# A change to a kernel

A Trainium2 kernel in raw Bass for eight cores. Each change is traced through the code before it is run; then its result is given, and at the end why.

## The inputs

From the reference program:

~~~python
kernel_name = 'mk_sandwich_d1_jaxref_1024_9f56c7'
def setup_inputs(seed: int = 0):
    np.random.seed(seed)
    _w = jnp.asarray
    def _L0_attn_setup():
        import jax, jax.numpy as jnp
        import numpy as np
        EPS = 1e-06
        def _phi(x):
            return jax.nn.elu(x) + 1.0
        key = jax.random.key(seed)
        k1, k2, k3, k4, k5 = jax.random.split(key, 5)
        B, S, H, Dh = (4, 4096, 16, 64)
        E = H * Dh
        query = jax.random.normal(k1, (B, S, E), dtype=jnp.float32)
        scale = 1.0 / np.sqrt(Dh)
        Wq = jax.random.normal(k2, (H, Dh, Dh), dtype=jnp.float32) * scale
        Wk = jax.random.normal(k3, (H, Dh, Dh), dtype=jnp.float32) * scale
        Wv = jax.random.normal(k4, (H, Dh, Dh), dtype=jnp.float32) * scale
        Wo = jax.random.normal(k5, (E, E), dtype=jnp.float32) * (1.0 / np.sqrt(E))
        return {'query': query, 'Wq': Wq, 'Wk': Wk, 'Wv': Wv, 'Wo': Wo}
    _L0_attn_in = _L0_attn_setup()
    def _L0_ffn_setup():
        import jax, jax.numpy as jnp
        import numpy as np
        D_MODEL = 1024
        key = jax.random.key(seed)
        k_x, k_w, k_a1, k_a2 = jax.random.split(key, 4)
        x = jax.random.normal(k_x, (4, 2048, D_MODEL), dtype=jnp.float32)
        weight = jax.random.normal(k_w, (D_MODEL, D_MODEL), dtype=jnp.float32) * 0.02
        aux_weight1 = jax.random.normal(k_a1, (D_MODEL, D_MODEL), dtype=jnp.float32) * 0.02
        aux_weight2 = jax.random.normal(k_a2, (D_MODEL, D_MODEL), dtype=jnp.float32) * 0.02
        bias = jnp.zeros((D_MODEL,), dtype=jnp.float32)
        return {'x': x, 'weight': weight, 'aux_weight1': aux_weight1, 'aux_weight2': aux_weight2, 'bias': bias}
    _L0_ffn_in = _L0_ffn_setup()
    _d = {
        "L0_attn_query": _L0_attn_in["query"],
        "L0_attn_Wq": _L0_attn_in["Wq"],
        "L0_attn_Wk": _L0_attn_in["Wk"],
        "L0_attn_Wv": _L0_attn_in["Wv"],
        "L0_attn_Wo": _L0_attn_in["Wo"],
        "L0_ffn_weight": _L0_ffn_in["weight"],
        "L0_ffn_aux_weight1": _L0_ffn_in["aux_weight1"],
        "L0_ffn_aux_weight2": _L0_ffn_in["aux_weight2"],
        "L0_ffn_bias": _L0_ffn_in["bias"],
    }
    _x0 = _d["L0_attn_query"]
    _d["L0_attn_query"] = jax.random.normal(jax.random.fold_in(jax.random.key(seed), 1), (16, 2048, 1024), dtype=_x0.dtype)
    del _x0
    return _d
~~~

## The kernel

This version passes the check below.

~~~python
import numpy as np
import concourse.bass as bass
import concourse.mybir as mybir
from concourse.bass_utils import run_bass_kernel_spmd
from contextlib import ExitStack
F32 = mybir.dt.float32
BF16 = mybir.dt.bfloat16
AF = mybir.ActivationFunctionType
ALU = mybir.AluOpType
D = 1024
NCH = 8
NCORES = 8
SEQ_PER_CORE = 2
SEQLEN = 2048
NT = SEQLEN // 128
NG = SEQ_PER_CORE * NT
ROWS = SEQ_PER_CORE * SEQLEN
EPS_LN = 1e-5
EPS_ATTN = 1e-6
ALPHA = 0.125
XNW = 132
GW = 74
B0 = 24
SLOTS = B0 + NG + 3
FIRST_Q = 8
FIRST_P = 16
NSTAGE = 2 * NCH
def k_tile(T):
    if 0 <= T < B0 + 4:
        return T
    return T - 4 if B0 + 8 <= T < B0 + 12 else None
def q_at(T):
    if 5 <= T < 17:
        return T - 5
    return T - 16 if 28 <= T < 48 else None
def den_at(T):
    s = T - B0
    if T == 17:
        return 0
    if s == 13:
        return 4
    return s // 4 + 1 if s >= 0 and s % 4 == 0 and s <= 24 and s != 12 else None
def b_tile(T):
    return T - B0 if B0 <= T < B0 + NG else None
def build_nc():
    nc = bass.Bass("TRN2", target_bir_lowering=False)
    x_d = nc.dram_tensor("x", [ROWS, D], F32, kind="ExternalInput").ap()
    wq_d = nc.dram_tensor("wq", [128, D], F32, kind="ExternalInput").ap()
    wk_d = nc.dram_tensor("wk", [128, D], F32, kind="ExternalInput").ap()
    wv_d = nc.dram_tensor("wv", [128, D], F32, kind="ExternalInput").ap()
    wo_d = nc.dram_tensor("wo", [D, D], F32, kind="ExternalInput").ap()
    wt_d = nc.dram_tensor("wt", [D, D], F32, kind="ExternalInput").ap()
    a1_d = nc.dram_tensor("a1", [D, D], F32, kind="ExternalInput").ap()
    a2_d = nc.dram_tensor("a2", [D, D], F32, kind="ExternalInput").ap()
    bias_d = nc.dram_tensor("bias", [1, D], F32, kind="ExternalInput").ap()
    eye_d = nc.dram_tensor("eye", [128, 128], F32, kind="ExternalInput").ap()
    y_d = nc.dram_tensor("y", [ROWS, D], F32, kind="ExternalOutput").ap()
    rden_d = nc.dram_tensor("rden_scratch", [NG // 4, 16, 512], BF16).ap()
    A = nc.alloc_sbuf_tensor
    wq_b = A("wq_b", [128, D], BF16)
    wk_b = A("wk_b", [128, D], BF16)
    wv_b = A("wv_b", [128, D], BF16)
    eye_b = A("eye_b", [128, 128], BF16)
    xnt = A("xnt", [128, NCH * SEQLEN], BF16)
    big_wt = A("big_wt", [128, NCH * D], BF16)
    big_a1 = A("big_a1", [128, NCH * D], BF16)
    wo_b = A("wo_b", [128, NCH * D], BF16)
    big_aq = A("big_aq", [128, 2 * NCH * D], BF16)
    first = A("first", [128, 3 * 2 * D + 2 * NCH * XNW], BF16)
    a2_b = big_aq[:, 0:NCH * D]
    q_b = big_aq[:, NCH * D:2 * NCH * D]
    p_b = big_wt
    kv_b = [big_a1[:], first[:, 0:NCH * D]]
    late = big_aq.bitcast(F32)
    x1_b = [late[:, i * D:(i + 1) * D] for i in range(5)]
    t_b = [late[:, (5 + i) * D:(6 + i) * D] for i in range(2)]
    xn2_b = [big_aq[:, (14 + i) * D:(15 + i) * D] for i in range(2)]
    xn2t_b = [A(f"xn2t_b{i}", [128, D], BF16) for i in range(2)]
    xa_b = [first.bitcast(F32)[:, i * D:(i + 1) * D] for i in range(3)]
    xn_b = [first[:, 6 * D + i * NCH * XNW:6 * D + (i + 1) * NCH * XNW] for i in range(2)]
    xn_b.append(A("xn_b2", [128, NCH * XNW], BF16)[:])
    xb_b = [A(f"xb_b{i}", [128, D], F32) for i in range(3)]
    ex_b = [A(f"ex_b{i}", [128, D], BF16) for i in range(2)]
    exq_b = [A(f"exq_b{i}", [128, D], BF16) for i in range(2)]
    kf_b = [A(f"kf_b{i}", [128, D], BF16) for i in range(2)]
    qf_b = [A(f"qf_b{i}", [128, NCH * 512], BF16) for i in range(3)]
    rdbc_b = A("rdbc_b", [128, NCH * 512], BF16)
    junk_b = A("junk_b", [128, D], BF16)
    bias_b = xb_b[NSTAGE % 3]
    den_s = A("den_s", [16, 512], F32)
    den_r = A("den_r", [128, 64], F32)
    rden_r = A("rden_r", [128, 64], BF16)
    gblk_b = A("gblk_b", [128, NCH * 128], BF16)
    gt_b = A("gt_b", [128, NCH * 128], BF16)
    zblk_b = A("zblk_b", [128, NCH * 16], BF16)
    pw_s = A("pw_s", [128, 1], F32)
    epsa_s = A("epsa_s", [128, 1], F32)
    nm1_s = A("nm1_s", [128, NG], F32)
    bn_s = [A(f"bn_s{i}", [128, 12], F32) for i in range(2)]
    ag_s = [A(f"ag_s{i}", [128, 2], F32) for i in range(2)]
    sw_s = [A(f"sw_s{i}", [128, 1], F32) for i in range(2)]
    nw_s = [A(f"nw_s{i}", [128, 1], F32) for i in range(2)]
    ve_s = A("ve_s", [128, 4], F32)
    r1_s = [A(f"r1_s{i}", [128, 1], F32) for i in range(2)]
    ss_s = [A(f"ss_s{i}", [128, 4], F32) for i in range(2)]
    r2_s = [A(f"r2_s{i}", [128, 1], F32) for i in range(2)]
    r3_s = [A(f"r3_s{i}", [128, 1], F32) for i in range(2)]
    mb3_s = [A(f"mb3_s{i}", [128, 1], F32) for i in range(2)]
    nm4_s = [A(f"nm4_s{i}", [128, 1], F32) for i in range(2)]
    r4_s = [A(f"r4_s{i}", [128, 1], F32) for i in range(2)]
    mb4_s = [A(f"mb4_s{i}", [128, 1], F32) for i in range(2)]
    PS_K = nc.alloc_psum_tensor("PS_K", [128, D], F32)
    PS_G = nc.alloc_psum_tensor("PS_G", [128, D], F32)
    PS_A = nc.alloc_psum_tensor("PS_A", [128, D], F32)
    PS_H = nc.alloc_psum_tensor("PS_H", [128, D], F32)
    ps_t = [PS_A[:, i * 512:(i + 1) * 512].bitcast(BF16) for i in range(2)]
    ps_gt = [ps_t[0], PS_G[:, 0:512].bitcast(BF16)]
    ps_kv = [PS_A, PS_G]
    def ps_den(b):
        return (PS_A if b == 0 else PS_H)[0:16, 512:1024]
    xnt3 = xnt.rearrange("p (c n) -> p c n", c=NCH)
    def chunk(buf, c, n=128):
        return buf[:, c * n:(c + 1) * n]
    def rows(g):
        return slice(g * 128, (g + 1) * 128)
    with ExitStack() as st:
        def sem(name):
            return st.enter_context(nc.semaphore(name))
        s_xa = [sem(f"xa_loaded{i}") for i in range(3)]
        s_xb = [sem(f"xb_loaded{i}") for i in range(3)]
        s_out = [sem(f"out_stored{i}") for i in range(5)]
        s_w = {n: sem(f"loaded_{n}") for n in ("eye", "wk", "wq", "wv", "a1", "a2")}
        s_ta = [sem(f"xn_transposed{i}") for i in range(2)]
        s_t2 = [sem(f"xn2_transposed{i}") for i in range(2)]
        s_den = sem("den_spread")
        s_rden = sem("rden_stored")
        s_rdbc = sem("rden_broadcast")
        g_const = sem("pool_const")
        g_s = sem("pool_small")
        g_xn = sem("pool_xn")
        g_w = sem("pool_weight_centred")
        g_r2 = sem("pool_r2")
        g_xn2 = sem("pool_xn2")
        g_m4 = sem("pool_m4")
        g_r4 = sem("pool_r4")
        g_x1 = sem("pool_x1_shifted")
        v_const = sem("dve_const")
        v_bn = sem("dve_bn")
        v_ag = sem("dve_ag")
        v_kf = sem("dve_kf")
        v_gz = sem("dve_gz")
        v_q = sem("dve_q_piece")
        v_p = sem("dve_p_piece")
        v_kv = sem("dve_kv_half")
        v_qf = sem("dve_qf")
        v_rd = sem("dve_rden")
        v_q2 = sem("dve_qf_scaled")
        v_x1 = sem("dve_x1")
        v_y = sem("dve_y")
        a_xt = sem("act_xnt")
        a_sw = sem("act_weight_sums")
        a_rk = sem("act_relu_k")
        a_ex = sem("act_exp_k")
        a_rl = sem("act_relu_q")
        a_eq = sem("act_exp_q")
        a_gt = sem("act_gt")
        a_kvt = sem("act_kvt")
        a_kv = sem("act_kv_half")
        a_den = sem("act_den")
        a_s2 = sem("act_ss2")
        a_s3 = sem("act_ss3")
        a_t = sem("act_tanh")
        a_s4 = sem("act_ss4")
        p_t1 = sem("pe_t1")
        p_k = sem("pe_k")
        p_g = sem("pe_g")
        p_gt = sem("pe_gt")
        p_kvt = sem("pe_kvt")
        p_qp = sem("pe_q_piece")
        p_pp = sem("pe_p_piece")
        p_kv = sem("pe_kv_half")
        p_q = sem("pe_q")
        p_d = sem("pe_den")
        p_a = sem("pe_a")
        p_h = sem("pe_h")
        st.enter_context(nc.allow_low_precision(
            "deliberate bf16 matmul-operand casts; fp32 accumulation and elementwise math"))
        st.enter_context(nc.allow_non_contiguous_dma("broadcasts and small spreads"))
        block = st.enter_context(nc.Block())
        def xb_index(g):
            return NSTAGE + 1 + g
        def wait_xb(e, n):
            e.wait_ge(s_xb[n % 3], 16 * (n // 3 + 1))
        def wait_xa(e, g):
            e.wait_ge(s_xa[g % 3], 16 * (g // 3 + 1))
        @block.sync
        def _(e):
            def load_a(g):
                if g >= 3:
                    e.wait_ge(g_xn, g - 2)
                e.dma_start(out=xa_b[g % 3], in_=x_d[rows(g), :]).then_inc(s_xa[g % 3], 16)
            def stage(n):
                if n >= 3:
                    e.wait_ge(g_w, n - 2)
                src = wt_d if n < NCH else wo_d
                e.dma_start(out=xb_b[n % 3][:], in_=src[rows(n % NCH), :]).then_inc(s_xb[n % 3], 16)
            def load_bias():
                e.wait_ge(g_w, NSTAGE - 2)
                e.dma_start(out=bias_b[:], in_=bias_d.broadcast_to([128, D])
                            ).then_inc(s_xb[NSTAGE % 3], 16)
            def load_b(g):
                n = xb_index(g)
                if g < 2:
                    e.wait_ge(g_w, n - 2)
                elif g == 2:
                    e.wait_ge(v_p, NCH)
                else:
                    e.wait_ge(v_x1, g - 2)
                e.dma_start(out=xb_b[n % 3][:], in_=x_d[rows(g), :]).then_inc(s_xb[n % 3], 16)
            def turn_a(g):
                t = g % NT
                e.wait_ge(g_xn, g + 1)
                e.wait_ge(p_q, t // 4 * 4 + 4)
                e.wait_ge(p_k, t + 1 if t < 2 else g - 1)
                for c in range(NCH):
                    e.dma_start_transpose(
                        out=xnt[:, c * SEQLEN + t * 128:c * SEQLEN + (t + 1) * 128],
                        in_=xn_b[g % 3][:, c * XNW + 2:c * XNW + 130]).then_inc(s_ta[g % 2], 16)
            def turn2(g):
                j = g % 2
                e.wait_ge(g_xn2, g + 1)
                if g >= 2:
                    e.wait_ge(p_h, g - 1)
                e.dma_start_transpose(out=xn2t_b[j].rearrange("p (c n) -> p c n", c=NCH),
                                      in_=xn2_b[j]).then_inc(s_t2[j], 16)
            def spread(b):
                e.wait_ge(a_den, b + 1)
                if b:
                    e.wait_ge(v_rd, b)
                e.dma_start(out=den_r[:], in_=den_s.rearrange("h (a b) -> h a b", b=64)
                            ).then_inc(s_den, 16)
            def broadcast(b):
                e.wait_ge(v_rd, b + 1)
                e.dma_start(out=rden_d[b].rearrange("h (a b) -> (h a) b", b=64), in_=rden_r[:]
                            ).then_inc(s_rden, 16)
                e.wait_ge(s_rden, 16 * (b + 1))
                if b:
                    e.wait_ge(v_q2, 4 * b)
                src = rden_d[b].rearrange("(c two) n -> two c n", two=2)
                for k in range(2):
                    e.dma_start(
                        out=rdbc_b[64 * k:64 * (k + 1), :].rearrange("p (c n) -> p c n", c=NCH),
                        in_=src[k:k + 1].broadcast_to([64, NCH, 512])).then_inc(s_rdbc, 16)
            def store(g):
                e.wait_ge(v_y, g + 1)
                e.dma_start(out=y_d[rows(g), :], in_=x1_b[g % 5]).then_inc(s_out[g % 5], 16)
            for i in range(3):
                load_a(i)
                stage(i)
            for T in range(-1, SLOTS):
                s = T - B0
                if b_tile(T - 1) is not None:
                    turn2(s - 1)
                u = k_tile(T + 1)
                if u is not None:
                    if u >= NT:
                        turn_a(u)
                    if u + 3 < NG:
                        load_a(u + 3)
                if 3 <= T + 3 < NSTAGE:
                    stage(T + 3)
                if T == NSTAGE - 2:
                    load_bias()
                if T in (NSTAGE, NSTAGE + 1):
                    load_b(T - NSTAGE)
                if T == B0 - 1:
                    load_b(2)
                b = den_at(T - 1)
                if b is not None:
                    broadcast(b)
                if s >= 0 and s + 3 < NG:
                    load_b(s + 3)
                b = den_at(T)
                if b is not None:
                    spread(b)
                if b_tile(T - 3) is not None:
                    store(s - 3)
            for i in range(5):
                e.wait_ge(s_out[i], 16 * ((NG - i + 4) // 5))
        @block.gpsimd
        def _(e):
            n_small = [0]
            def small(inst):
                inst.then_inc(g_s, 1)
                n_small[0] += 1
            def settle():
                e.wait_ge(g_s, n_small[0])
            def load(name, dst, src):
                e.dma_start(out=dst, in_=src).then_inc(s_w[name], 16)
            def big(name, dst, src):
                load(name, dst.rearrange("p (c n) -> p c n", c=NCH),
                     src.rearrange("(c p) n -> p c n", p=128))
            def rstd(k, dst, var, scale):
                ve = ve_s[:, k:k + 1]
                small(e.tensor_scalar(ve, var, scale, float(EPS_LN), ALU.mult, ALU.add))
                settle()
                return e.tensor_tensor(dst, ve, pw_s[:], ALU.pow)
            def norm1(g):
                j = g % 2
                e.wait_ge(v_ag, g + 1)
                small(rstd(0, r1_s[j][:], ag_s[j][:, 1:2], 1.0))
                small(e.tensor_scalar(nm1_s[:, g:g + 1], ag_s[j][:, 0:1], -1.0, 0.0,
                                      ALU.mult, ALU.add))
                settle()
                wait_xa(e, g)
                if g >= 3:
                    e.wait_ge(p_g, g - 2)
                xo = xn_b[g % 3].rearrange("p (c n) -> p c n", n=XNW)
                e.tensor_scalar(xo[:, :, 2:130], xa_b[g % 3].rearrange("p (c n) -> p c n", n=128),
                                nm1_s[:, g:g + 1], r1_s[j][:], ALU.add, ALU.mult).then_inc(g_xn, 1)
            def centre(n):
                j = n % 2
                e.wait_ge(a_sw, n + 1)
                small(e.tensor_scalar(nw_s[j][:], sw_s[j][:], -1.0 / D, 0.0, ALU.mult, ALU.add))
                settle()
                wait_xb(e, n)
                dst = big_wt if n < NCH else wo_b
                e.tensor_scalar(chunk(dst, n % NCH, D), xb_b[n % 3][:], nw_s[j][:], 1.0,
                                ALU.add, ALU.mult).then_inc(g_w, 1)
            def mean4(g):
                j = g % 2
                e.wait_ge(a_t, g + 1)
                if g >= 2:
                    e.wait_ge(a_s4, g - 1)
                e.tensor_scalar(nm4_s[j][:], ss_s[j][:, 2:3], -1.0 / D, 0.0,
                                ALU.mult, ALU.add).then_inc(g_m4, 1)
            def rstd4(g):
                j = g % 2
                e.wait_ge(a_s4, g + 1)
                if g >= 2:
                    e.wait_ge(v_y, g - 1)
                rstd(3, r4_s[j][:], ss_s[j][:, 3:4], 1.0 / D).then_inc(g_r4, 1)
            def shift4(g):
                j = g % 2
                e.wait_ge(g_r4, g + 1)
                e.wait_ge(g_m4, g + 1)
                small(e.tensor_scalar(mb4_s[j][:], nm4_s[j][:], r4_s[j][:], 0.0,
                                      ALU.mult, ALU.add))
                settle()
                e.wait_ge(a_s3, g + 1)
                e.wait_ge(g_xn2, g + 1)
                e.tensor_scalar(x1_b[g % 5], x1_b[g % 5], mb4_s[j][:], 1.0,
                                ALU.add, ALU.mult).then_inc(g_x1, 1)
            def rstd2(g):
                j = g % 2
                e.wait_ge(a_s2, g + 1)
                if g >= 2:
                    e.wait_ge(v_x1, g - 1)
                if g:
                    e.wait_ge(g_r2, g)
                rstd(1, r2_s[j][:], ss_s[j][:, 0:1], 1.0 / D).then_inc(g_r2, 1)
            def norm3(g):
                j = g % 2
                e.wait_ge(a_s3, g + 1)
                small(rstd(2, r3_s[j][:], ss_s[j][:, 1:2], 1.0 / D))
                settle()
                small(e.tensor_scalar(mb3_s[j][:], nm1_s[:, g:g + 1], r3_s[j][:], float(ALPHA),
                                      ALU.mult, ALU.add))
                settle()
                if g >= 2:
                    e.wait_ge(s_t2[j], 16 * (g // 2))
                e.tensor_scalar(xn2_b[j], x1_b[g % 5], r3_s[j][:], mb3_s[j][:],
                                ALU.mult, ALU.add).then_inc(g_xn2, 1)
            load("eye", eye_b[:], eye_d)
            load("wk", wk_b[:], wk_d)
            e.memset(pw_s[:], -0.5).then_inc(g_const, 1)
            for i in range(3):
                xo = xn_b[i].rearrange("p (c n) -> p c n", n=XNW)
                e.memset(xo[:, :, 0:2], 1.0).then_inc(g_const, 1)
                e.memset(xo[:, :, 130:132], 1.0).then_inc(g_const, 1)
            big("a1", big_a1, a1_d)
            load("wq", wq_b[:], wq_d)
            load("wv", wv_b[:], wv_d)
            big("a2", a2_b, a2_d)
            e.wait_ge(g_const, 7)
            norm1(0)
            for T in range(SLOTS):
                s = T - B0
                if b_tile(T - 3) is not None:
                    mean4(s - 3)
                if k_tile(T + 1) is not None:
                    norm1(k_tile(T + 1))
                if T < NSTAGE:
                    centre(T)
                if b_tile(T - 3) is not None:
                    rstd4(s - 3)
                if b_tile(T) is not None:
                    rstd2(s)
                if b_tile(T - 3) is not None:
                    shift4(s - 3)
                if b_tile(T) is not None:
                    norm3(s)
        @block.tensor
        def _(e):
            def mm(out, lhsT, rhs, start, stop):
                return e.matmul(out, lhsT, rhs, start=start, stop=stop, skip_group_check=True)
            k_free = [None]
            def t1(g):
                e.wait_ge(g_xn, g + 1)
                if g >= 2:
                    e.wait_ge(a_xt, g - 1)
                for c in range(NCH):
                    i = e.transpose(chunk(ps_t[g % 2], c), xn_b[g % 3][:, c * XNW + 2:c * XNW + 130],
                                    eye_b[:])
                i.then_inc(p_t1, 1)
            def k_feat(g):
                t = g % NT
                if g < NT:
                    e.wait_ge(a_xt, g + 1)
                else:
                    e.wait_ge(s_ta[g % 2], 16 * NCH * (t // 2 + 1))
                if k_free[0]:
                    e.wait_ge(*k_free[0])
                for c in range(NCH):
                    i = mm(chunk(PS_K, c), xnt[:, c * SEQLEN + t * 128:c * SEQLEN + (t + 1) * 128],
                           chunk(wk_b, c), True, True)
                i.then_inc(p_k, 1)
                k_free[0] = (a_ex, g + 1)
            def gram(g):
                t = g % NT
                e.wait_ge(v_kf, g + 1)
                if g == NT:
                    e.wait_ge(v_gz, 1)
                for c in range(NCH):
                    for k in range(2):
                        lo = c * XNW + (1, 66)[k]
                        i = mm(PS_G[64 * k:64 * (k + 1), c * GW:c * GW + 65],
                               kf_b[g % 2][:, c * 128 + 64 * k:c * 128 + 64 * (k + 1)],
                               xn_b[g % 3][:, lo:lo + 65], t == 0 and c in (0, 7), t == NT - 1)
                i.then_inc(p_g, 1)
            def gram_t(seq):
                e.wait_ge(v_gz, seq + 1)
                if seq == 0:
                    e.wait_ge(a_xt, NT)
                for c in range(NCH):
                    i = e.transpose(chunk(ps_gt[seq], c), chunk(gblk_b, c), eye_b[:])
                i.then_inc(p_gt, 1)
            def kv_t(seq):
                e.wait_ge(a_gt, seq + 1)
                if seq == 0:
                    e.wait_ge(s_w["wv"], 16)
                    e.wait_ge(a_den, 1)
                for c in range(NCH):
                    i = mm(chunk(ps_kv[seq], c), chunk(wv_b, c), chunk(gt_b, c), True, True)
                i.then_inc(p_kvt, 1)
            def kv_piece(seq, c):
                e.wait_ge(a_kvt, seq + 1)
                if seq == 0 and c == 0:
                    e.wait_ge(g_w, NSTAGE)
                n = seq * NCH + c
                for h in range(2):
                    if c:
                        e.wait_ge((a_kv, v_kv)[h], n)
                    mm(ps_kv[seq][:, h * 512:(h + 1) * 512], chunk(gt_b, c),
                       chunk(wo_b, c, D)[:, h * 512:(h + 1) * 512], True, True).then_inc(p_kv, 1)
            def q_half(i, h):
                if h == 0:
                    if i == 0:
                        e.wait_ge(s_w["a1"], 16)
                        e.wait_ge(g_w, NCH)
                    else:
                        e.wait_ge(v_q, i)
                for k in range(NCH):
                    r = mm(PS_H[:, h * 512:(h + 1) * 512],
                           chunk(big_a1, k, D)[:, i * 128:(i + 1) * 128],
                           chunk(big_wt, k, D)[:, h * 512:(h + 1) * 512], k == 0, k == NCH - 1)
                if h:
                    r.then_inc(p_qp, 1)
            def p_half(i, h):
                if h == 0:
                    if i == 0:
                        e.wait_ge(s_w["a2"], 16)
                        e.wait_ge(v_q, NCH)
                    else:
                        e.wait_ge(v_p, i)
                for k in range(NCH):
                    r = mm(PS_H[:, h * 512:(h + 1) * 512],
                           chunk(q_b, k, D)[:, i * 128:(i + 1) * 128],
                           chunk(a2_b, k, D)[:, h * 512:(h + 1) * 512], k == 0, k == NCH - 1)
                if h:
                    r.then_inc(p_pp, 1)
            def q_step(i):
                b, p = i % NT // 4, i % 4
                if i < NT:
                    e.wait_ge(a_xt, 4 * b + 4)
                if i == 0:
                    e.wait_ge(s_w["wq"], 16)
                e.wait_ge(*k_free[0])
                for c2 in range(2):
                    c = 2 * p + c2
                    r = mm(chunk(PS_K, c2, 512), chunk(wq_b, c),
                           xnt[:, c * SEQLEN + b * 512:c * SEQLEN + (b + 1) * 512], True, True)
                r.then_inc(p_q, 1)
                k_free[0] = (a_eq, i + 1)
            def den(b, s):
                e.wait_ge(v_qf, 4 * b + 4)
                e.wait_ge(v_gz, b // 4 + 1)
                if b == 0:
                    e.wait_ge(a_xt, NT)
                elif s < 3:
                    e.wait_ge(v_p, NCH)
                else:
                    e.wait_ge(a_t, s - 2)
                for c in range(NCH):
                    r = mm(ps_den(b), chunk(zblk_b, c, 16), chunk(qf_b[b % 3], c, 512),
                           c == 0, c == NCH - 1)
                r.then_inc(p_d, 1)
            def attend(g):
                b, seq, t = g // 4, g // NT, g % NT
                e.wait_ge(v_q2, 4 * b + 4)
                if t == 0:
                    e.wait_ge(a_kv, NCH * (seq + 1))
                    e.wait_ge(v_kv, NCH * (seq + 1))
                if g:
                    e.wait_ge(v_x1, g)
                for h in range(2):
                    for c in range(NCH):
                        lo = c * 512 + t % 4 * 128
                        r = mm(PS_A[:, h * 512:(h + 1) * 512], qf_b[b % 3][:, lo:lo + 128],
                               chunk(kv_b[seq], c, D)[:, h * 512:(h + 1) * 512],
                               c == 0, c == NCH - 1)
                r.then_inc(p_a, 1)
            def ffn(g, b):
                e.wait_ge(s_t2[g % 2], 16 * (g // 2 + 1))
                if g:
                    e.wait_ge(a_t, g)
                else:
                    e.wait_ge(v_p, NCH)
                for h in range(2):
                    if h and b is not None:
                        e.wait_ge(a_den, b + 1)
                    for c in range(NCH):
                        r = mm(PS_H[:, h * 512:(h + 1) * 512], chunk(xn2t_b[g % 2], c),
                               chunk(p_b, c, D)[:, h * 512:(h + 1) * 512], c == 0, c == NCH - 1)
                r.then_inc(p_h, 1)
            e.wait_ge(s_w["eye"], 16)
            e.wait_ge(s_w["wk"], 16)
            for T in range(SLOTS):
                s = T - B0
                last, b, i = k_tile(T - 1), den_at(T), q_at(T)
                if T < B0:
                    if T < NT:
                        t1(T)
                    if FIRST_Q <= T < FIRST_Q + NCH:
                        q_half(T - FIRST_Q, 0)
                    if FIRST_P <= T < FIRST_P + NCH:
                        p_half(T - FIRST_P, 0)
                    if i is not None:
                        q_step(i)
                    if FIRST_Q <= T < FIRST_Q + NCH:
                        q_half(T - FIRST_Q, 1)
                    if last is not None:
                        gram(last)
                    if T == 17:
                        gram_t(0)
                        den(0, s)
                    if T == 18:
                        kv_t(0)
                    if 19 <= T < 23:
                        kv_piece(0, 2 * (T - 19))
                    if FIRST_P <= T < FIRST_P + NCH:
                        p_half(T - FIRST_P, 1)
                    if 19 <= T < 23:
                        kv_piece(0, 2 * (T - 19) + 1)
                else:
                    if b_tile(T) is not None:
                        attend(s)
                    if last is not None:
                        gram(last)
                    if i is not None:
                        q_step(i)
                    if b is not None:
                        den(b, s)
                    if s == 15:
                        for c in range(NCH // 2):
                            kv_piece(1, c)
                    if b_tile(T - 2) is not None:
                        ffn(s - 2, b)
                    if s == 13:
                        gram_t(1)
                    if s == 14:
                        kv_t(1)
                    if s == 15:
                        for c in range(NCH // 2, NCH):
                            kv_piece(1, c)
                if k_tile(T) is not None:
                    k_feat(k_tile(T))
        @block.vector
        def _(e):
            def stats1(g):
                j = g % 2
                wait_xa(e, g)
                if g >= 2:
                    e.wait_ge(g_xn, g - 1)
                e.bn_stats(bn_s[j][:, 0:6], xa_b[g % 3][:, 0:512])
                e.bn_stats(bn_s[j][:, 6:12], xa_b[g % 3][:, 512:1024]).then_inc(v_bn, 1)
                e.wait_ge(v_bn, g + 1)
                e.bn_aggr(ag_s[j][:], bn_s[j][:]).then_inc(v_ag, 1)
            def kf(g):
                j = g % 2
                e.wait_ge(a_ex, g + 1)
                e.wait_ge(a_rk, g + 1)
                e.scalar_tensor_tensor(kf_b[j][:], ex_b[j][:], 1.0, kf_b[j][:], ALU.min, ALU.add
                                       ).then_inc(v_kf, 1)
            def qf(i):
                e.wait_ge(a_eq, i + 1)
                e.wait_ge(a_rl, i + 1)
                dst = chunk(qf_b[i // 4 % 3], i % 4, D)
                e.scalar_tensor_tensor(dst, exq_b[i % 2][:], 1.0, dst, ALU.min, ALU.add
                                       ).then_inc(v_qf, 1)
            def gram_out(seq):
                e.wait_ge(p_g, (seq + 1) * NT)
                if seq:
                    e.wait_ge(p_gt, seq)
                    e.wait_ge(p_d, 4 * seq)
                e.tensor_copy(
                    bass.AP(gblk_b, 0, [[1024, 64], [128, NCH], [1, 64]]),
                    bass.AP(PS_G, 1, [[1024, 64], [GW, NCH], [1, 64]]))
                e.tensor_copy(
                    bass.AP(gblk_b, 64 * 1024 + 64, [[1024, 64], [128, NCH], [1, 64]]),
                    bass.AP(PS_G, 64 * 1024, [[1024, 64], [GW, NCH], [1, 64]]))
                e.tensor_copy(bass.AP(zblk_b, 0, [[128, 64], [18, NCH]]),
                              bass.AP(PS_G, 0, [[1024, 64], [GW, NCH]]))
                e.tensor_copy(bass.AP(zblk_b, 64 * 128 + 1, [[128, 64], [18, NCH]]),
                              bass.AP(PS_G, 64 * 1024 + 64, [[1024, 64], [GW, NCH]])
                              ).then_inc(v_gz, 1)
            def q_out(i):
                e.wait_ge(p_qp, i + 1)
                e.tensor_copy(chunk(q_b, i, D), PS_H[:]).then_inc(v_q, 1)
            def p_out(i):
                e.wait_ge(p_pp, i + 1)
                if i == 0:
                    wait_xb(e, NSTAGE)
                e.scalar_tensor_tensor(chunk(p_b, i, D), bias_b[:], 1.0 / (ALPHA * D), PS_H[:],
                                       ALU.mult, ALU.add).then_inc(v_p, 1)
            def kv_out(seq, c):
                e.wait_ge(p_kv, 2 * (seq * NCH + c) + 2)
                e.tensor_copy(chunk(kv_b[seq], c, D)[:, 512:1024], ps_kv[seq][:, 512:1024]
                              ).then_inc(v_kv, 1)
            def recip(b):
                e.wait_ge(s_den, 16 * (b + 1))
                if b:
                    e.wait_ge(s_rden, 16 * b)
                e.reciprocal(rden_r[:], den_r[:]).then_inc(v_rd, 1)
            def scale_q(b):
                e.wait_ge(s_rdbc, 32 * (b + 1))
                e.wait_ge(p_d, b + 1)
                for p in range(4):
                    e.tensor_tensor(chunk(qf_b[b % 3], p, D), chunk(qf_b[b % 3], p, D),
                                    chunk(rdbc_b, p, D), ALU.mult).then_inc(v_q2, 1)
            def resid(g):
                e.wait_ge(p_a, g + 1)
                wait_xb(e, xb_index(g))
                e.wait_ge(g_r2, g + 1)
                if g >= 5:
                    e.wait_ge(s_out[g % 5], 16 * (g // 5))
                e.scalar_tensor_tensor(x1_b[g % 5], PS_A[:], r2_s[g % 2][:],
                                       xb_b[xb_index(g) % 3][:], ALU.mult, ALU.add
                                       ).then_inc(v_x1, 1)
            def finish(g):
                e.wait_ge(g_x1, g + 1)
                e.wait_ge(g_r4, g + 1)
                e.scalar_tensor_tensor(x1_b[g % 5], t_b[g % 2], r4_s[g % 2][:], x1_b[g % 5],
                                       ALU.mult, ALU.add).then_inc(v_y, 1)
            e.memset(gblk_b[:], 0.0).then_inc(v_const, 1)
            e.memset(zblk_b[:], 0.0).then_inc(v_const, 1)
            e.memset(epsa_s[:], float(EPS_ATTN)).then_inc(v_const, 1)
            e.wait_ge(v_const, 3)
            stats1(0)
            for T in range(SLOTS):
                s = T - B0
                if k_tile(T + 1) is not None:
                    stats1(k_tile(T + 1))
                if k_tile(T - 1) is not None:
                    kf(k_tile(T - 1))
                if T == 17:
                    gram_out(0)
                if s == 13:
                    gram_out(1)
                b = den_at(T - 1)
                if b is not None:
                    recip(b)
                if T < B0 and q_at(T) is not None:
                    qf(q_at(T))
                if 19 <= T < 23:
                    kv_out(0, 2 * (T - 19))
                if FIRST_Q <= T < FIRST_Q + NCH:
                    q_out(T - FIRST_Q)
                if FIRST_P <= T < FIRST_P + NCH:
                    p_out(T - FIRST_P)
                if 19 <= T < 23:
                    kv_out(0, 2 * (T - 19) + 1)
                if b_tile(T) is not None:
                    resid(s)
                if T >= B0 and q_at(T) is not None:
                    qf(q_at(T))
                if s == 15:
                    for c in range(NCH // 2):
                        kv_out(1, c)
                if b_tile(T - 3) is not None:
                    finish(s - 3)
                if s == 15:
                    for c in range(NCH // 2, NCH):
                        kv_out(1, c)
                b = den_at(T - 2)
                if b is not None:
                    scale_q(b)
        @block.scalar
        def _(e):
            last_junk = [None]
            def junk():
                if last_junk[0]:
                    e.wait_ge(*last_junk[0])
                return junk_b[:]
            def cache(g):
                t = g % NT
                e.wait_ge(p_t1, g + 1)
                e.activation(xnt3[:, :, t * 128:(t + 1) * 128],
                             ps_t[g % 2].rearrange("p (c n) -> p c n", c=NCH),
                             AF.Copy).then_inc(a_xt, 1)
            def weight_sums(n):
                wait_xb(e, n)
                if n >= 2:
                    e.wait_ge(g_w, n - 1)
                e.activation(junk(), xb_b[n % 3][:], AF.Identity,
                             accum_out=sw_s[n % 2][:]).then_inc(a_sw, 1)
                last_junk[0] = (a_sw, n + 1)
            def phi_k(g):
                e.wait_ge(p_k, g + 1)
                if g >= 2:
                    e.wait_ge(p_g, g - 1)
                    e.wait_ge(v_kf, g - 1)
                e.activation(kf_b[g % 2][:], PS_K[:], AF.Relu).then_inc(a_rk, 1)
                e.activation(ex_b[g % 2][:], PS_K[:], AF.Exp).then_inc(a_ex, 1)
            def phi_q(i):
                b = i // 4
                e.wait_ge(p_q, i + 1)
                if b >= 3:
                    e.wait_ge(p_a, 4 * (b - 2))
                e.activation(chunk(qf_b[b % 3], i % 4, D), PS_K[:], AF.Relu).then_inc(a_rl, 1)
                if i >= 2:
                    e.wait_ge(v_qf, i - 1)
                e.activation(exq_b[i % 2][:], PS_K[:], AF.Exp).then_inc(a_eq, 1)
            def gram_t_out(seq):
                e.wait_ge(p_gt, seq + 1)
                if seq:
                    e.wait_ge(p_kv, 2 * NCH * seq)
                e.activation(gt_b[:], ps_gt[seq], AF.Copy).then_inc(a_gt, 1)
            def kv_t_out(seq):
                e.wait_ge(p_kvt, seq + 1)
                e.wait_ge(a_gt, seq + 1)
                e.activation(gt_b[:], ps_kv[seq][:], AF.Copy).then_inc(a_kvt, 1)
            def kv_out(seq, c):
                e.wait_ge(p_kv, 2 * (seq * NCH + c) + 1)
                if seq and c == 0:
                    e.wait_ge(p_g, NG)
                e.activation(chunk(kv_b[seq], c, D)[:, 0:512], ps_kv[seq][:, 0:512], AF.Copy
                             ).then_inc(a_kv, 1)
            def den_out(b):
                e.wait_ge(p_d, b + 1)
                if b:
                    e.wait_ge(s_den, 16 * b)
                e.activation(den_s[:], ps_den(b), AF.Identity, bias=epsa_s[0:16, :]
                             ).then_inc(a_den, 1)
            def tanh(g):
                j = g % 2
                e.wait_ge(p_h, g + 1)
                if g >= 2:
                    e.wait_ge(v_y, g - 1)
                    e.wait_ge(g_m4, g - 1)
                e.activation(t_b[j], PS_H[:], AF.Tanh, accum_out=ss_s[j][:, 2:3]).then_inc(a_t, 1)
            def square4(g):
                j = g % 2
                e.wait_ge(g_m4, g + 1)
                e.wait_ge(a_t, g + 1)
                if g >= 2:
                    e.wait_ge(g_r4, g - 1)
                e.activation(junk(), t_b[j], AF.Square, bias=nm4_s[j][:],
                             accum_out=ss_s[j][:, 3:4]).then_inc(a_s4, 1)
                last_junk[0] = (a_s4, g + 1)
            def square2(g):
                j = g % 2
                e.wait_ge(p_a, g + 1)
                if g >= 2:
                    e.wait_ge(g_r2, g - 1)
                e.activation(junk(), PS_A[:], AF.Square, accum_out=ss_s[j][:, 0:1]
                             ).then_inc(a_s2, 1)
                last_junk[0] = (a_s2, g + 1)
            def square3(g):
                j = g % 2
                e.wait_ge(v_x1, g + 1)
                if g >= 2:
                    e.wait_ge(g_xn2, g - 1)
                e.activation(junk(), x1_b[g % 5], AF.Square, bias=nm1_s[:, g:g + 1],
                             accum_out=ss_s[j][:, 1:2]).then_inc(a_s3, 1)
                last_junk[0] = (a_s3, g + 1)
            e.wait_ge(v_const, 3)
            for T in range(SLOTS):
                s = T - B0
                if b_tile(T - 3) is not None:
                    tanh(s - 3)
                if k_tile(T - 1) is not None:
                    phi_k(k_tile(T - 1))
                if T < NT:
                    cache(T)
                if b_tile(T - 3) is not None:
                    square4(s - 3)
                if b_tile(T) is not None:
                    square2(s)
                if q_at(T) is not None:
                    phi_q(q_at(T))
                if T < NSTAGE:
                    weight_sums(T)
                if T == 17:
                    gram_t_out(0)
                if T == 18:
                    kv_t_out(0)
                if 19 <= T < 23:
                    kv_out(0, 2 * (T - 19))
                    kv_out(0, 2 * (T - 19) + 1)
                if den_at(T) is not None:
                    den_out(den_at(T))
                if s == 15:
                    for c in range(NCH // 2):
                        kv_out(1, c)
                if b_tile(T) is not None:
                    square3(s)
                if s == 13:
                    gram_t_out(1)
                if s == 14:
                    kv_t_out(1)
                if s == 15:
                    for c in range(NCH // 2, NCH):
                        kv_out(1, c)
    return nc
def kernel(L0_attn_query, L0_attn_Wq, L0_attn_Wk, L0_attn_Wv, L0_attn_Wo,
           L0_ffn_weight, L0_ffn_aux_weight1, L0_ffn_aux_weight2, L0_ffn_bias):
    f32 = np.float32
    x = np.ascontiguousarray(np.asarray(L0_attn_query, dtype=f32))
    Wq = np.asarray(L0_attn_Wq, dtype=f32)
    Wk = np.asarray(L0_attn_Wk, dtype=f32)
    Wv = np.asarray(L0_attn_Wv, dtype=f32)
    wq = np.zeros((128, NCH, 128), dtype=f32)
    wk = np.zeros((128, NCH, 128), dtype=f32)
    wv = np.zeros((128, NCH, 128), dtype=f32)
    for c in range(NCH):
        for k in range(2):
            s = slice(64 * k, 64 * k + 64)
            wq[s, c, s] = Wq[2 * c + k]
            wk[s, c, s] = Wk[2 * c + k]
            wv[s, c, s] = Wv[2 * c + k]
    common = {
        "wq": wq.reshape(128, D),
        "wk": wk.reshape(128, D),
        "wv": wv.reshape(128, D),
        "wo": np.ascontiguousarray(np.asarray(L0_attn_Wo, dtype=f32)),
        "wt": np.ascontiguousarray(np.asarray(L0_ffn_weight, dtype=f32).T),
        "a1": np.ascontiguousarray(np.asarray(L0_ffn_aux_weight1, dtype=f32)),
        "a2": np.ascontiguousarray(np.asarray(L0_ffn_aux_weight2, dtype=f32)),
        "bias": np.ascontiguousarray(
            np.asarray(L0_ffn_bias, dtype=f32).reshape(1, D)),
        "eye": np.eye(128, dtype=f32),
    }
    B = x.shape[0]
    xr = x.reshape(B, SEQLEN, D)
    in_maps = []
    for c in range(NCORES):
        xc = np.ascontiguousarray(
            xr[c * SEQ_PER_CORE:(c + 1) * SEQ_PER_CORE].reshape(ROWS, D))
        in_maps.append({"x": xc, **common})
    nc = build_nc()
    res = run_bass_kernel_spmd(nc, in_maps, core_ids=list(range(NCORES)))
    out = np.empty((B, SEQLEN, D), dtype=np.float32)
    for c in range(NCORES):
        out[c * SEQ_PER_CORE:(c + 1) * SEQ_PER_CORE] = \
            res.results[c]["y"].reshape(SEQ_PER_CORE, SEQLEN, D)
    return out.reshape(x.shape)
~~~

## The check

Each version is built for the chip and then run in the instruction-level simulator with its race detector on. The run must end, and the outputs must be finite and agree with the reference within bounds. A version can fail by a data race, a semaphore race, a deadlock, NaN or inf, wrong values, a read of memory that it has not written, or a refusal by the build. The simulator fills memory that was never written with NaN and refuses most reads of bytes that still belong to an earlier tile.

## Change 1, to the kernel above

~~~diff
--- before.py
+++ after.py
@@ -18,8 +18,6 @@
 EPS_LN = 1e-5
 EPS_ATTN = 1e-6
 ALPHA = 0.125
-XNW = 132
-GW = 74
 B0 = 24
 SLOTS = B0 + NG + 3
 FIRST_Q = 8
@@ -30,8 +28,8 @@
         return T
     return T - 4 if B0 + 8 <= T < B0 + 12 else None
 def q_at(T):
-    if 5 <= T < 17:
-        return T - 5
+    if 11 <= T < 23:
+        return T - 11
     return T - 16 if 28 <= T < 48 else None
 def den_at(T):
     s = T - B0
@@ -66,7 +64,7 @@
     big_a1 = A("big_a1", [128, NCH * D], BF16)
     wo_b = A("wo_b", [128, NCH * D], BF16)
     big_aq = A("big_aq", [128, 2 * NCH * D], BF16)
-    first = A("first", [128, 3 * 2 * D + 2 * NCH * XNW], BF16)
+    first = A("first", [128, 8 * D], BF16)
     a2_b = big_aq[:, 0:NCH * D]
     q_b = big_aq[:, NCH * D:2 * NCH * D]
     p_b = big_wt
@@ -77,8 +75,7 @@
     xn2_b = [big_aq[:, (14 + i) * D:(15 + i) * D] for i in range(2)]
     xn2t_b = [A(f"xn2t_b{i}", [128, D], BF16) for i in range(2)]
     xa_b = [first.bitcast(F32)[:, i * D:(i + 1) * D] for i in range(3)]
-    xn_b = [first[:, 6 * D + i * NCH * XNW:6 * D + (i + 1) * NCH * XNW] for i in range(2)]
-    xn_b.append(A("xn_b2", [128, NCH * XNW], BF16)[:])
+    xn_b = [first[:, (6 + i) * D:(7 + i) * D] for i in range(2)] + [A("xn_b2", [128, D], BF16)[:]]
     xb_b = [A(f"xb_b{i}", [128, D], F32) for i in range(3)]
     ex_b = [A(f"ex_b{i}", [128, D], BF16) for i in range(2)]
     exq_b = [A(f"exq_b{i}", [128, D], BF16) for i in range(2)]
@@ -93,6 +90,7 @@
     gblk_b = A("gblk_b", [128, NCH * 128], BF16)
     gt_b = A("gt_b", [128, NCH * 128], BF16)
     zblk_b = A("zblk_b", [128, NCH * 16], BF16)
+    ones_b = A("ones_b", [128, 2], BF16)
     pw_s = A("pw_s", [128, 1], F32)
     epsa_s = A("epsa_s", [128, 1], F32)
     nm1_s = A("nm1_s", [128, NG], F32)
@@ -116,6 +114,8 @@
     ps_t = [PS_A[:, i * 512:(i + 1) * 512].bitcast(BF16) for i in range(2)]
     ps_gt = [ps_t[0], PS_G[:, 0:512].bitcast(BF16)]
     ps_kv = [PS_A, PS_G]
+    def ps_att(g):
+        return PS_G if g > NT and g % 2 else PS_A
     def ps_den(b):
         return (PS_A if b == 0 else PS_H)[0:16, 512:1024]
     xnt3 = xnt.rearrange("p (c n) -> p c n", c=NCH)
@@ -222,10 +222,8 @@
                 e.wait_ge(g_xn, g + 1)
                 e.wait_ge(p_q, t // 4 * 4 + 4)
                 e.wait_ge(p_k, t + 1 if t < 2 else g - 1)
-                for c in range(NCH):
-                    e.dma_start_transpose(
-                        out=xnt[:, c * SEQLEN + t * 128:c * SEQLEN + (t + 1) * 128],
-                        in_=xn_b[g % 3][:, c * XNW + 2:c * XNW + 130]).then_inc(s_ta[g % 2], 16)
+                e.dma_start_transpose(out=xnt3[:, :, t * 128:(t + 1) * 128], in_=xn_b[g % 3]
+                                      ).then_inc(s_ta[g % 2], 16)
             def turn2(g):
                 j = g % 2
                 e.wait_ge(g_xn2, g + 1)
@@ -315,9 +313,8 @@
                 wait_xa(e, g)
                 if g >= 3:
                     e.wait_ge(p_g, g - 2)
-                xo = xn_b[g % 3].rearrange("p (c n) -> p c n", n=XNW)
-                e.tensor_scalar(xo[:, :, 2:130], xa_b[g % 3].rearrange("p (c n) -> p c n", n=128),
-                                nm1_s[:, g:g + 1], r1_s[j][:], ALU.add, ALU.mult).then_inc(g_xn, 1)
+                e.tensor_scalar(xn_b[g % 3], xa_b[g % 3], nm1_s[:, g:g + 1], r1_s[j][:],
+                                ALU.add, ALU.mult).then_inc(g_xn, 1)
             def centre(n):
                 j = n % 2
                 e.wait_ge(a_sw, n + 1)
@@ -359,13 +356,14 @@
                 if g:
                     e.wait_ge(g_r2, g)
                 rstd(1, r2_s[j][:], ss_s[j][:, 0:1], 1.0 / D).then_inc(g_r2, 1)
-            def norm3(g):
+            def norm3(g, before):
                 j = g % 2
                 e.wait_ge(a_s3, g + 1)
                 small(rstd(2, r3_s[j][:], ss_s[j][:, 1:2], 1.0 / D))
                 settle()
                 small(e.tensor_scalar(mb3_s[j][:], nm1_s[:, g:g + 1], r3_s[j][:], float(ALPHA),
                                       ALU.mult, ALU.add))
+                before()
                 settle()
                 if g >= 2:
                     e.wait_ge(s_t2[j], 16 * (g // 2))
@@ -374,19 +372,16 @@
             load("eye", eye_b[:], eye_d)
             load("wk", wk_b[:], wk_d)
             e.memset(pw_s[:], -0.5).then_inc(g_const, 1)
-            for i in range(3):
-                xo = xn_b[i].rearrange("p (c n) -> p c n", n=XNW)
-                e.memset(xo[:, :, 0:2], 1.0).then_inc(g_const, 1)
-                e.memset(xo[:, :, 130:132], 1.0).then_inc(g_const, 1)
+            e.memset(ones_b[:], 1.0).then_inc(g_const, 1)
             big("a1", big_a1, a1_d)
             load("wq", wq_b[:], wq_d)
             load("wv", wv_b[:], wv_d)
             big("a2", a2_b, a2_d)
-            e.wait_ge(g_const, 7)
+            e.wait_ge(g_const, 2)
             norm1(0)
             for T in range(SLOTS):
                 s = T - B0
-                if b_tile(T - 3) is not None:
+                if NG + 1 <= s < NG + 3:
                     mean4(s - 3)
                 if k_tile(T + 1) is not None:
                     norm1(k_tile(T + 1))
@@ -399,7 +394,7 @@
                 if b_tile(T - 3) is not None:
                     shift4(s - 3)
                 if b_tile(T) is not None:
-                    norm3(s)
+                    norm3(s, lambda: mean4(s - 2) if s >= 2 else None)
         @block.tensor
         def _(e):
             def mm(out, lhsT, rhs, start, stop):
@@ -410,15 +405,14 @@
                 if g >= 2:
                     e.wait_ge(a_xt, g - 1)
                 for c in range(NCH):
-                    i = e.transpose(chunk(ps_t[g % 2], c), xn_b[g % 3][:, c * XNW + 2:c * XNW + 130],
-                                    eye_b[:])
+                    i = e.transpose(chunk(ps_t[g % 2], c), chunk(xn_b[g % 3], c), eye_b[:])
                 i.then_inc(p_t1, 1)
             def k_feat(g):
                 t = g % NT
                 if g < NT:
                     e.wait_ge(a_xt, g + 1)
                 else:
-                    e.wait_ge(s_ta[g % 2], 16 * NCH * (t // 2 + 1))
+                    e.wait_ge(s_ta[g % 2], 16 * (t // 2 + 1))
                 if k_free[0]:
                     e.wait_ge(*k_free[0])
                 for c in range(NCH):
@@ -433,10 +427,12 @@
                     e.wait_ge(v_gz, 1)
                 for c in range(NCH):
                     for k in range(2):
-                        lo = c * XNW + (1, 66)[k]
-                        i = mm(PS_G[64 * k:64 * (k + 1), c * GW:c * GW + 65],
-                               kf_b[g % 2][:, c * 128 + 64 * k:c * 128 + 64 * (k + 1)],
-                               xn_b[g % 3][:, lo:lo + 65], t == 0 and c in (0, 7), t == NT - 1)
+                        hs = slice(c * 128 + 64 * k, c * 128 + 64 * (k + 1))
+                        mm(PS_G[64 * k:64 * (k + 1), c * 64:(c + 1) * 64], kf_b[g % 2][:, hs],
+                           xn_b[g % 3][:, hs], t == 0 and c == 0, t == NT - 1)
+                for c in range(NCH):
+                    i = mm(PS_G[:, 512 + c:513 + c], chunk(kf_b[g % 2], c), ones_b[:, 0:1],
+                           t == 0 and c == 0, t == NT - 1)
                 i.then_inc(p_g, 1)
             def gram_t(seq):
                 e.wait_ge(v_gz, seq + 1)
@@ -521,12 +517,14 @@
                 if t == 0:
                     e.wait_ge(a_kv, NCH * (seq + 1))
                     e.wait_ge(v_kv, NCH * (seq + 1))
-                if g:
+                if g > NT + 1:
+                    e.wait_ge(v_x1, g - 1)
+                elif g:
                     e.wait_ge(v_x1, g)
                 for h in range(2):
                     for c in range(NCH):
                         lo = c * 512 + t % 4 * 128
-                        r = mm(PS_A[:, h * 512:(h + 1) * 512], qf_b[b % 3][:, lo:lo + 128],
+                        r = mm(ps_att(g)[:, h * 512:(h + 1) * 512], qf_b[b % 3][:, lo:lo + 128],
                                chunk(kv_b[seq], c, D)[:, h * 512:(h + 1) * 512],
                                c == 0, c == NCH - 1)
                 r.then_inc(p_a, 1)
@@ -623,17 +621,13 @@
                 if seq:
                     e.wait_ge(p_gt, seq)
                     e.wait_ge(p_d, 4 * seq)
-                e.tensor_copy(
-                    bass.AP(gblk_b, 0, [[1024, 64], [128, NCH], [1, 64]]),
-                    bass.AP(PS_G, 1, [[1024, 64], [GW, NCH], [1, 64]]))
-                e.tensor_copy(
-                    bass.AP(gblk_b, 64 * 1024 + 64, [[1024, 64], [128, NCH], [1, 64]]),
-                    bass.AP(PS_G, 64 * 1024, [[1024, 64], [GW, NCH], [1, 64]]))
-                e.tensor_copy(bass.AP(zblk_b, 0, [[128, 64], [18, NCH]]),
-                              bass.AP(PS_G, 0, [[1024, 64], [GW, NCH]]))
-                e.tensor_copy(bass.AP(zblk_b, 64 * 128 + 1, [[128, 64], [18, NCH]]),
-                              bass.AP(PS_G, 64 * 1024 + 64, [[1024, 64], [GW, NCH]])
-                              ).then_inc(v_gz, 1)
+                for k in range(2):
+                    e.tensor_copy(
+                        bass.AP(gblk_b, 64 * k * 1025, [[1024, 64], [128, NCH], [1, 64]]),
+                        bass.AP(PS_G, 64 * k * 1024, [[1024, 64], [64, NCH], [1, 64]]))
+                    i = e.tensor_copy(bass.AP(zblk_b, 64 * k * 128 + k, [[128, 64], [18, NCH]]),
+                                      bass.AP(PS_G, 64 * k * 1024 + 512, [[1024, 64], [1, NCH]]))
+                i.then_inc(v_gz, 1)
             def q_out(i):
                 e.wait_ge(p_qp, i + 1)
                 e.tensor_copy(chunk(q_b, i, D), PS_H[:]).then_inc(v_q, 1)
@@ -664,7 +658,7 @@
                 e.wait_ge(g_r2, g + 1)
                 if g >= 5:
                     e.wait_ge(s_out[g % 5], 16 * (g // 5))
-                e.scalar_tensor_tensor(x1_b[g % 5], PS_A[:], r2_s[g % 2][:],
+                e.scalar_tensor_tensor(x1_b[g % 5], ps_att(g)[:], r2_s[g % 2][:],
                                        xb_b[xb_index(g) % 3][:], ALU.mult, ALU.add
                                        ).then_inc(v_x1, 1)
             def finish(g):
@@ -793,7 +787,7 @@
                 e.wait_ge(p_a, g + 1)
                 if g >= 2:
                     e.wait_ge(g_r2, g - 1)
-                e.activation(junk(), PS_A[:], AF.Square, accum_out=ss_s[j][:, 0:1]
+                e.activation(junk(), ps_att(g)[:], AF.Square, accum_out=ss_s[j][:, 0:1]
                              ).then_inc(a_s2, 1)
                 last_junk[0] = (a_s2, g + 1)
             def square3(g):
~~~

### Trace

1. The diff, in order.
- `XNW`, `GW` are removed. `first` becomes `[128, 8*D]`, and the `xn_b` tiles become plain `[128, D]`.
- `q_at`: q steps 0..11 move from T=5..16 to T=11..22.
- `ones_b` [128,2] is new, with a Pool memset; `g_const` totals 2.
- `ps_att(g)`: PS_G for odd g above 16, otherwise PS_A. It is used in `attend`, `square2` and `resid`, and the `v_x1` wait in `attend` is loosened.
- `turn_a`: one transpose DMA, +16 instead of +128 on `s_ta`; `k_feat` waits for the smaller count.
- `norm1` writes a flat tile; `t1` reads flat chunks.
- `norm3` takes a callback, `mean4(s - 2)`; the old call remains only for s=33, 34.
- `gram`: Gram blocks in PS_G bank 0, key sums in columns 512..519 (bank 1). `gram_out` is rewritten.

2. Leftover names. `XNW` appeared in `first`, `xn_b`, `turn_a`, `norm1`, the memset loop, `t1` and `gram`, and `GW` in `gram` and `gram_out`. Every one of these is rewritten. `first` needs 3·2D + 2·D = 8D, exactly its size, and `kv_b[1]` takes 8D too.

3. Does `ones_b` have a writer ordered before `gram` reads it? Pool memsets it with `then_inc(g_const, 1)`, then runs `e.wait_ge(g_const, 2)` before `norm1(0)`. The two memsets are `pw_s` and `ones_b`, so 2 is the full count. PE's `t1(0)` waits `g_xn` ≥ 1, which follows that wait. Ordered.

4. Gram accumulation flags. At t=0, c=0, k=0 the start clears bank 0 on partitions 0..63, and k=1 clears it on 64..127. Later c write other columns whose bits are clear, so they overwrite. c=7 ends at column 512, still in bank 0. The ones matmuls start at c=0, clearing bank 1 on all four quadrants; columns 513..519 then overwrite at t=0 and accumulate for t=1..15. The Trainium skill on PSUM gives this region as the 2 KiB bank by the quadrants written, and allows one `first_mm` followed by disjoint columns. At g=16 the starts recur after `v_gz` ≥ 1.

5. `gram_out` indices. For k=1, `64 * k * 1025` = 65600 = 64·1024 + 64, the lower diagonal block. The source steps 64 per c, matching the writes. The sums come from column 512+c; `zblk_b` offset 18c + k is 16c + (2c+k), the head's column. Output column c of `chunk(kf_b, c)` times ones is the key sum, with partitions 0..63 for the even head. Each copy has one PSUM input and an SBUF output. Values match.

6. `turn_a`. The output `xnt3[:, :, t*128:...]` is [128,8,128] and the input [128,1024], the same operand shapes as `turn2`, with a chunk stride of 2048. Starts are multiples of 256 bytes, dtype is bf16, and SP issues it, within the Trainium skill's DMA transpose constraints. Counts: g=16 waits `s_ta[0]` ≥ 16, g=18 ≥ 32, g=30 ≥ 128. Can two transposes on one semaphore be in flight? g=18 waits `p_k` ≥ 17, so `k_feat(16)` has already seen 16. No partial counts mix.

7. Q schedule. q steps 0, 3, 7, 11 run at T=11, 14, 18, 22.
- `den(0)` at T=17 needs `v_qf` ≥ 4: available from T=14. `den` b=1 at T=24 needs 8, b=2 at T=28 needs 12; both are met.
- Could turned tiles overwrite unread `xnt`? g=16 waits `p_q` ≥ 4, g=20 (SP T=19) waits 8, g=24 (SP T=23) waits 12. Each finishes on PE at T=14, 18, 22, before `k_feat` of that g, so there is neither overwrite nor cycle.
- At T=17, PE does `q_step(6)`, then `gram(16)` waiting `v_gz`. DVE does `kf(16)`, `gram_out(0)`, `qf(6)`. `gram_out` needs `p_g` ≥ 16, from PE T=16. ACT does `phi_k(16)`, `phi_q(6)`, `gram_t_out`. No wait points backwards.
- At T=19..22, `qf` precedes `kv_out` and `p_out` on DVE, and `q_step` precedes `kv_piece` and the second `p_half` on PE. The orders agree.

8. Does `mean4(s-2)` inside `norm3(s)` deadlock? Pool in slot s waits `a_t` ≥ s-1, meaning `tanh(s-2)`, which ACT reaches in slot s+1. That needs `ffn(s-2)` in PE slot s, whose `s_t2` comes from `turn2(s-2)`, issued in SP slot s-1 after Pool's previous slot. ACT must first finish slot s: `square4(s-3)` needs `g_m4` ≥ s-2, now supplied in Pool slot s-1; `square3(s)` needs `resid(s)`, which needs `rstd2(s)`, before `norm3` on Pool. `tanh(s-2)` needs `v_y` ≥ s-3, which `finish(s-4)` gives in slot s-1.

9. The heavy slot s=15. Pool runs `rstd4(12)`, `rstd2(15)`, `shift4(12)`, then waits. DVE runs `resid(15)`, half of `kv_out`, `finish(12)` (needs `shift4(12)`, done), then the rest. PE's later `kv_piece` follow `ffn(13)`; ACT finishes its `kv_out` and then runs `tanh(13)`. Nothing here needs `g_xn2` for 15. No cycle. The first call is s=2 (g=0), the last callback s=31 (g=29); s=33, 34 give g=30, 31. All 32 occur once, in order.

10. Callback hazards. `mean4(g)` overwrites `nm4_s[j]`, read by `square4(g-2)` (waited through `a_s4` ≥ g-1) and by `shift4(g-2)`, settled in Pool slot s-1. `settle()` counts only `g_s`; `mean4` increments `g_m4`, so the count holds.

11. `ps_att`. `attend(16)` uses PS_A after `v_x1` ≥ 16. `attend(17)` takes PS_G after `attend(16)` waited `a_kv` and `v_kv` ≥ 16, which closes all reads of the kv pieces there. `attend(18)` on PS_A waits `v_x1` ≥ 17, so `resid(16)` is done; `attend(31)` on PS_G waits 30, so `resid(29)`. Is ACT's `square2(g-2)` also closed? `resid(g-2)` waits `g_r2` ≥ g-1, which Pool raises after `a_s2` ≥ g-1. It is closed transitively. PE and the readers then sit on different banks. Reader and writer choose the same buffer by the same function.

12. `norm1` reuse of `xn_b[g % 3]` waits `p_g` ≥ g-2, covering `gram(g-3)`, including its new reads of the tile. The transpose DMA of g-3 was awaited by `k_feat`, before that `gram` on PE. Covered.

13. No fault stands. The riskiest new access is the alternating PS_G write in `attend`, closed by `e.wait_ge(v_x1, g - 1)`; next is Pool's early `mean4` wait, closed by the slot order. A residual doubt is the strided three-dimensional transpose output. The forecast is that this version should pass.

Verdict before the run: it passes the check (chance of passing: 88 in 100).

### Result

The version passed the check.

## Why change 1 passed

A near version deadlocked:

~~~text
DeadlockException: Deadlock detected!
simulate(): machine quiescent with 5 timeline(s) still parked — deadlock:
  Core 0: PL waits for ACT, ACT waits for PL.
  Core 0: PL is stuck at I-1796 (EventSemaphore, just before kernel.py:303): act_ss4 (Sem159) is 30 and must be >= 31. ACT I-6633 (Activation, kernel.py:782) would add 1, but comes 4 instructions after I-6629, where ACT is stuck; 1 more instruction would add to it.
  Core 0: ACT is stuck at I-6629 (EventSemaphore, just after kernel.py:775): pool_m4 (Sem130) is 30 and must be >= 31. PL I-1810 (TensorScalarPtr, kernel.py:332) would add 1, but comes 14 instructions after I-1796, where PL is stuck.
[cut]
~~~

From that version to this one:

~~~diff
--- before.py
+++ after.py
@@ -382,6 +382,6 @@
             for T in range(SLOTS):
                 s = T - B0
-                if NG + 2 <= s < NG + 4:
-                    mean4(s - 2 - 1)
+                if NG + 1 <= s < NG + 3:
+                    mean4(s - 3)
                 if k_tile(T + 1) is not None:
                     norm1(k_tile(T + 1))
~~~

The riskiest place is `mean4`. `square4(g)` on ACT waits `g_m4` ≥ g+1, and Pool's later `rstd4(g)` waits `a_s4` ≥ g+1. So `mean4(g)` must be reached on Pool before `rstd4(g)`, for every g from 0 to 31. The change issues it early through `norm3(s, lambda: mean4(s - 2) if s >= 2 else None)`. `norm3` is called only while `b_tile(T)` holds, so s=2..31 give g=0..29. The line `if NG + 1 <= s < NG + 3:` adds s=33 and s=34, which are g=30 and g=31 and stand before `rstd4(s - 3)` in the slot.

The near version tested `NG + 2 <= s < NG + 4`. As `SLOTS` ends at s=34, only `mean4(31)` remained and nothing issued `mean4(30)`. At s=33 Pool went straight to `rstd4(30)`: `act_ss4` is 30 and must be 31. ACT sat in `square4(30)`: `pool_m4` is 30 and must be 31. The only further adder, I-1810, is 14 instructions behind the stuck Pool wait; it is `mean4(31)`, since only `mean4` increments `g_m4`.

The rule comes from the code and the message: an in-order queue must reach an increment before its own wait that depends on it.

The early call does wait, on `a_t`, but that wait closes no cycle: `tanh(s-2)` in ACT slot s+1 needs nothing Pool issues after that call.

The trace in hindsight. The forecast was right. Steps 8 and 9 decided it: step 8 showed that the early `mean4` wait closes no cycle, and step 9 counted s=2..31 as g=0..29 and s=33, 34 as g=30, 31, "All 32 occur once, in order". The near version lacks exactly g=30 of that count. The residual doubt of step 13, the strided transpose output in `turn_a`, is settled for the build and simulator, not for a chip (not run). No second fault was named.

To carry over. When a per-tile call moves earlier in a skewed slot loop and a tail condition supplies the remaining tiles, list every tile index from both call sites and check that each increment is issued before the same queue's wait that depends on it.
